# A change to a kernel

A Trainium2 kernel in raw Bass. Each change is traced through the code before it is run; then its result is given, and at the end why.

## The inputs

From the reference program:

~~~python
kernel_name = 'mk_conv_attn_hybrid_d2_conv_nhwc256_r2_672dbb'
~~~

The reference program's inputs, by name, type and shape:

~~~text
x: float32 [4, 32, 32, 128]
L0_conv_v_w: float32 [128, 256]
L0_conv_v_b: float32 [256]
L0_conv_qd_w: float32 [128, 144]
L0_conv_qd_b: float32 [144]
L0_conv_qs_w: float32 [128, 72]
L0_conv_qw_w: float32 [128, 72]
L0_conv_qw_b: float32 [72]
L0_conv_out_w: float32 [256, 128]
L0_conv_out_b: float32 [128]
L0_conv_prior: float32 [1, 1, 1, 1, 9, 2]
L0_conv_dscale: float32 [1, 1, 1, 8, 1, 1]
L1_attn_W_x: float32 [256, 128]
L1_attn_b_x: float32 [256]
L1_attn_W_slice: float32 [32, 32]
L1_attn_b_slice: float32 [32]
L1_attn_W_temp: float32 [1, 32]
L1_attn_b_temp: float32 [1]
L1_attn_W_out: float32 [128, 256]
L1_attn_b_out: float32 [128]
L1_ffn_Wr: float32 [128, 8]
L1_ffn_br: float32 [8]
L1_ffn_ln_g: float32 [8, 128]
L1_ffn_ln_b: float32 [8, 128]
L1_ffn_W1: float32 [8, 128, 512]
L1_ffn_b1: float32 [8, 512]
L1_ffn_W2: float32 [8, 512, 128]
L1_ffn_b2: float32 [8, 128]
~~~

## The kernel

This version passes the check below. Parts that the changes do not touch are left out, as marked.

~~~python
from contextlib import ExitStack
from collections import namedtuple
import concourse.bass as bass
from concourse import mybir
F32 = mybir.dt.float32
I32 = mybir.dt.int32
U32 = mybir.dt.uint32
ALU = mybir.AluOpType
ACT = mybir.ActivationFunctionType
AX = mybir.AxisListType.X
P = 128
B, HH, WW, C = 4, 32, 32, 128
N = HH * WW
NT = N // P
# ... lines 15 to 19 left out
HALF_ROWS = 64
# ... lines 21 to 39 left out
HG, S, DH = 4, 32, 32
LOG_NEG_LOG_EPS = 2.625792
EPS = 1e-5
E, HID = 8, 512
# ... lines 44 to 66 left out
PE_STEPS = {9: ("turn_tn",), 10: ("xpT0",), 11: ("xpT1",), 12: ("temps",), 13: ("xp0",), 15: ("xp1",),
            18: ("logits0",), 19: ("logits1",), 20: ("logits2",), 21: ("logits3",), 23: ("turn_e0",),
            25: ("turn_e1",), 26: ("sums",), 27: ("M",), 28: ("out",), 35: ("turn_xt",), 36: ("router",),
            43: ("ranks",), 44: ("turn_gate",), 45: ("b2",)}
ACT_STEPS = {5: ("std",), 9: ("tnT",), 10: ("xpT0",), 11: ("xpT1",), 18: ("logits0",), 19: ("logits1",),
             20: ("logits2",), 21: ("logits3", "exp0"), 23: ("e0", "exp1"), 25: ("e1",), 27: ("M",),
             31: ("std1",), 35: ("xt",), 36: ("std2",), 38: ("exp",), 44: ("gateT",)}
DVE_STEPS = {3: ("stats",), 6: ("normalise",), 8: ("bout",), 12: ("temps",), 13: ("recip0",), 14: ("xp0",),
             15: ("recip1",), 16: ("xp1",), 18: ("logits0",), 19: ("logits1", "max0"), 20: ("logits2",),
             21: ("logits3", "max1"), 25: ("norms",), 26: ("bdE",), 28: ("add",), 29: ("stats1",),
             32: ("normalise1",), 34: ("stats2",), 36: ("top",), 38: ("normalise2",), 40: ("gates",), 43: ("rows",),
             44: ("columns0",), 45: ("b2",), 46: ("columns1",), 47: ("columns2",)}
# ... lines 79 to 141 left out
def share_of(slot, first, slots, count):
    at = slot - first
    return range(count * at // slots, count * (at + 1) // slots) if 0 <= at < slots else range(0)
def conv_attn_moe(nc, t_in, out):
    x_d = t_in["x"].rearrange("b h w c -> (b h w) c").rearrange("(b t p) c -> b p t c", t=NT, p=P)
    out_d = out.rearrange("b h w c -> (b h w) c").rearrange("(b t p) c -> b p t c", t=NT, p=P)
    with ExitStack() as ctx:
        def sb(name, shape, dt=F32):
            return ctx.enter_context(nc.sbuf_tensor(name, shape, dt))
        def sem(name):
            return ctx.enter_context(nc.semaphore(name))
        s = namedtuple("Events", EVENTS.split())(*[sem(n) for n in EVENTS.split()])
        rows_loaded = (s.rows_even, s.rows_odd)
        values_loaded = (s.values_even, s.values_odd)
        rows_dram = nc.dram_tensor("set_rows", [B, P, G * KINDS * SETS], F32, kind="Internal").ap()
        sorted_dram = nc.dram_tensor("sorted_rows", [ROWS * P, C], F32, kind="Internal").ap()
        expert_dram = nc.dram_tensor("expert_rows", [ROWS * P, C], F32, kind="Internal").ap()
        values_dram = nc.dram_tensor("group_values", [B, G, N, GC], F32, kind="Internal").ap()
        ident = sb("ident", [P, P])
        gn_avg = sb("gn_avg", [P, P])
        head_mask = sb("head_mask", [P, P])
        head_pick = sb("head_pick", [P, P])
        wq = sb("wq", [C, COLS])
        wv = sb("wv", [C, G * GC])
        qbias = sb("qbias", [P, COLS])
        vbias = sb("vbias", [P, G * GC])
        prior_b = sb("prior_b", [P, K, 2])
        dscale_b = sb("dscale_b", [P, G])
        outw = sb("outw", [P, G, C])
        outb_b = sb("outb_b", [P, C])
        boutb_b = sb("boutb_b", [P, C])
        bx_b = sb("bx_b", [P, 256])
        bx_col = sb("bx_col", [P, 2])
        bslice_raw = sb("bslice_raw", [P, 1])
        bslice_col = sb("bslice_col", [P, 1])
        btemp_col = sb("btemp_col", [P, 1])
        wxT = sb("wxT", [C, 256])
        woutT = sb("woutT", [P, 2, C])
        ws_bd = sb("ws_bd", [P, P])
        wt_col = sb("wt_col", [P, 1])
        wt_bd = sb("wt_bd", [P, P])
        wr = sb("wr", [C, E])
        br_b = sb("br_b", [P, E])
        lngT = sb("lngT", [C, E])
# ... lines 186 to 192 stand in the diff
        pos = sb("pos", [P, 2, SET_TILES * K])
        row_i = sb("row_i", [P, 2], I32)
        row_f = sb("row_f", [P, 1])
        pick = sb("pick", [P, NV])
        past = sb("past", [P, NA - 1])
        lane = sb("lane", [P, NA - 2])
        count = sb("count", [P, GRID])
        zeros = sb("zeros", [P, P])
        ones = sb("ones", [P, P])
        earlier = sb("earlier", [P, P])
        before_e = sb("before_e", [P, E, E])
        full_tiles = sb("full_tiles", [P, E])
        x_tok = sb("x_tok", [P, TILES, C])
        rw = sb("rw", [P, 2, KINDS, SETS])
        vd = sb("vd", [P, 2, GRID, GC])
        ysb = sb("ysb", [P, DEPTH, CHUNK, NU, GRID])
        xsb = sb("xsb", [P, DEPTH, CHUNK, NV, GRID])
        asb = sb("asb", [P, GRID, NI, AM])
        osp = sb("osp", [P, 2, NI, NU, NJ * AM])
        REGION = 11776
        region = sb("region", [P, REGION])
        at = [0]
        def part(n):
            at[0] += n
            assert at[0] <= REGION, at[0]
            return region[:, at[0] - n:at[0]]
        xwide = part(N + 8)
        xnorm = xwide[:, 0:N]
        xdiff = part(N)
        v_flat = part(NT * G * GC)
        v_sb = v_flat.rearrange("p (t m) -> p t m", t=NT)
        q_flat = part(4 * QN)[0:SETS, :]
        q_all = q_flat.rearrange("p (q g i a k) -> p q g i a k", q=4, g=G, i=NI, a=NA)
        turn_flat = part(G * KINDS * P)
        turn_in = turn_flat.rearrange("p (g r i n) -> p g r i n", g=G, r=KINDS, i=NI)
        ring_flat = ring[:, :, :, :].rearrange("p r w n -> p (r w n)")
        rowstage = ring_flat[:, 0:G * KINDS * SETS].rearrange("p (g r n) -> p g r n", g=G, r=KINDS)
        row_diff = ring_flat[:, G * KINDS * SETS:G * KINDS * SETS + N]
        stage = picked[:, :, :].rearrange("p m c -> p (m c)")[:, 0:8 * P]
        wx_raw = stage[:, 0:2 * P].rearrange("p (h c) -> p h c", h=2)
        wout_raw = stage[:, 2 * P:4 * P]
        ws_raw = stage[:, 4 * P:5 * P]
        lng = stage[0:E, 5 * P:6 * P]
        lnb = stage[0:E, 6 * P:7 * P]
        b1_raw = stage[0:EJ, 7 * P:8 * P]
        early = asb[:, :, :, :].rearrange("p x i n -> p (x i n)")
        wd_raw = early[:, 0:2 * G * K]
        bd_raw = early[:, 2 * G * K:4 * G * K]
        pos_n = SET_TILES * K
        pos_i = early[:, 4 * G * K:4 * G * K + 2 * pos_n].bitcast(I32).rearrange("p (d n) -> p d n", d=2)
        grid_i = early[:, 4 * G * K + 2 * pos_n:4 * G * K + 2 * pos_n + GRID].bitcast(I32)
        at[0] = 0
        tn_tok = part(NT * C).rearrange("p (t c) -> p t c", t=NT)
        tnT = part(N)
        xpT = part(2 * N).rearrange("p (h n) -> p h n", h=2)
        Slices = namedtuple("Slices", "temp rtemp xp_tok eT e_tok bdE Msb")
        def slices(temp, rtemp, xp_tok, eT, e_tok, bdE, Msb):
            return Slices(temp, rtemp, xp_tok.rearrange("p (t c) -> p t c", t=NT),
                          eT.rearrange("p (h n) -> p h n", h=2), e_tok.rearrange("p (t c) -> p t c", t=NT),
                          bdE.rearrange("p (h n) -> p h n", h=2), Msb.rearrange("p (h n) -> p h n", h=2))
        woven_slices = slices(part(512), part(512), part(NT * 256), part(2 * N), part(NT * 256), part(2 * P), part(2 * P))
        x_flat = xsb[:, :, :, :, :].rearrange("p d s v x -> p (d s v x)")
        y_flat = ysb[:, :, :, :, :].rearrange("p d s u y -> p (d s u y)")
        last_slices = slices(y_flat[:, 0:512], y_flat[:, 512:1024], x_flat[:, 0:2 * N], x_flat[:, 2 * N:4 * N],
                             x_flat[:, 4 * N:6 * N], y_flat[:, 1024:1024 + 2 * P], y_flat[:, 1024 + 2 * P:1024 + 4 * P])
# ... lines 258 to 264 stand in the diff
        row_marks = part(TOP * NT * E).rearrange("p (c t e) -> p c t e", c=TOP, e=E)
        tile_marks = part(E * E).rearrange("p (i e) -> p i e", e=E)
        owner = part(ROWS * E).rearrange("p (i e) -> p i e", e=E)
        owner_col = part(ROWS * HJ * E).rearrange("p (i j e) -> p i j e", j=HJ, e=E)
        assert at[0] <= REGION - ROWS * C - ROWS * P - 2 * HID
        at[0] = REGION - ROWS * C - ROWS * P - 2 * HID
        xsT = part(ROWS * P).rearrange("p (i n) -> p i n", i=ROWS)
        hT = part(2 * HID).rearrange("p (r j n) -> p r j n", r=2, j=HJ)
        rows_in = region[:, REGION - ROWS * C:REGION].rearrange("p (i c) -> p i c", i=ROWS)
        assert at[0] <= REGION - ROWS * C
        last_rows = x_flat[:, 0:ROWS * C].rearrange("p (i c) -> p i c", i=ROWS)
        last_xsT = x_flat[:, ROWS * C:ROWS * (C + P)].rearrange("p (i n) -> p i n", i=ROWS)
        resident = asb[:, :, :, :].rearrange("p x i n -> p (x i n)")[:, 0:E * 2 * HID]\
            .rearrange("p (e w n) -> p e w n", e=E, w=2)
        tail_ring = tuple(buffer.rearrange("p (w n) -> p w n", w=2) for buffer in (
            vd[:, 0, :, :].rearrange("p x c -> p (x c)"), vd[:, 1, :, :].rearrange("p x c -> p (x c)"),
            osp[:, 0, :, :, :].rearrange("p i u n -> p (i u n)")[:, 0:2 * HID],
            osp[:, 1, :, :, :].rearrange("p i u n -> p (i u n)")[:, 0:2 * HID]))
        def rows_of_tile(b, i):
            return rows_in[:, i, :] if b < B - 1 else last_rows[:, i, :]
        def row_chunk(b, q):
            return (rows_in if b < B - 1 else last_rows)[:, CHUNKS[q]:CHUNKS[q + 1], :]
        def turned_rows(b, i):
            return xsT[:, i, :] if b < B - 1 else last_xsT[:, i, :]
        gn_stats = sb("gn_stats", [P, 2, 6])
        gn_mv = sb("gn_mv", [P, 2])
        gn_diff = sb("gn_diff", [P, 1])
        gn_mean = sb("gn_mean", [P, 1])
        gn_spread = sb("gn_spread", [P, 1])
        gn_std = sb("gn_std", [P, 1])
        gn_r = sb("gn_r", [P, 1])
        f_stats = sb("f_stats", [P, NT, 6])
        f_mv = sb("f_mv", [P, NT, 2])
        f_sd = sb("f_sd", [P, NT])
        f_r = sb("f_r", [P, NT])
        norms = sb("norms", [P, NT, 4])
        a_max = sb("a_max", [P, 2])
        a_nmax = sb("a_nmax", [P, 2])
        a_sum = sb("a_sum", [P, 2])
        a_rs = sb("a_rs", [P, 2])
        a_norm = sb("a_norm", [P, 2])
        a_rn = sb("a_rn", [P, 2])
        a_sc = sb("a_sc", [P, 2])
        gate = sb("gate", [P, NT, E])
        gate2 = sb("gate2", [P, NT, E])
        chosen = sb("chosen", [P, TOP, NT, E])
        marks = sb("marks", [P, NT + 1, E])
        by_two = sb("by_two", [P, NT + 2, E])
        by_four = sb("by_four", [P, NT + 4, E])
        tile_count = sb("tile_count", [P, E])
        first_tile = sb("first_tile", [P, E])
        row_f32 = sb("row_f32", [P, TOP * NT])
        row_no = sb("row_no", [P, 2, TOP * NT], U32)
        reached = sb("reached", [P, ROWS, E + 1])
        owner_f = sb("owner_f", [P, ROWS])
        owner_no = sb("owner_no", [P, 2, ROWS], I32)
        scale_col = sb("scale_col", [P, 2, ROWS])
        shift_col = sb("shift_col", [P, 2, ROWS])
        b1_col = sb("b1_col", [P, 2, ROWS, HJ])
        g_w = sb("g_w", [P, 2, TOP, NT])
        rl = sb("rl", [P, NT, E])
        top_v = sb("top_v", [P, NT, 8])
        top_i = sb("top_i", [P, NT, 8], U32)
        top_f = sb("top_f", [P, NT, 2])
        g_d = sb("g_d", [P, NT])
        g_e = sb("g_e", [P, NT])
        g_den = sb("g_den", [P, NT])
        ps = ctx.enter_context(nc.psum_tensor("ps", [P, 8, 512], F32))
        def grid_of(bank):
            return ps[:, bank, 512 - GRID:512]
        def units_of(bank):
            return ps[:, bank + 1, 512 - GRID:512]
        PRODUCT_BANK = (4, 0, 2, 4, 0, 2, 4, 0, 2, 0)
        POSITIONS_MADE, EARLY_CLEAR, TURN_CLEAR, EDGE_CLEAR, ALL_MADE = 9, 10, 13, 14, 22
        def pcol(bank, t):
            return ps[:, bank + t // 4, (t % 4) * P:(t % 4 + 1) * P]
        def two(bank):
            return ps[:, bank:bank + 2, :].rearrange("p a n -> p (a n)")
        def image(b):
            return x_tok[:, b * NT:(b + 1) * NT, :]
        def bank_of(b, use):
            return 6 if b < B - 1 else (4, 2, 0)[use % 3]
        def hidden_bank(b, i):
            return 6 if b < B - 1 else i % 4
        def expert_bank(b, i):
            return 7 if b < B - 1 else 4 + i % 2
        def ring_of(b, i):
            r = i % RING
            return r, b * len(range(r, ROWS, RING)) + i // RING + 1
        def ring_part(b, i, w):
# ... lines 355 to 360 stand in the diff
            return 6 if b else 6 - 2 * h
        def project_bank(ig):
            return 6 if ig < IMAGES_GROUPS - 1 else 4
        def rows_of(ig):
            return rowstage[:, ig, :, :] if ig < 2 else rw[:, ig % 2, :, :]
        def wait_rows(eng, ig):
            if ig < 2:
                eng.wait_ge(s.rows_copied, 1)
            else:
                eng.wait_ge(rows_loaded[ig % 2], 16 * (ig // 2))
        def chunk_of(ch):
            cc = ch % len(CHUNK_SETS)
            return ch // len(CHUNK_SETS), CHUNK_FIRST[cc], CHUNK_SETS[cc]
        def wait_taken(eng, slots):
            eng.wait_ge(s.a_taken, slots - LIFTED[slots])
            if LIFTED[slots]:
                eng.wait_ge(s.a_lifted, LIFTED[slots])
        def first_column(n):
            at = n % GROUP_SLOTS
            return NV * sum(sum(PAIRS, ())[:at]), NV * PAIRS[at // PARTS][at % PARTS]
        def own_wait(eng):
            eng.sem_inc(s.own_wait, 1)
        block = ctx.enter_context(nc.Block())
        loads = {"conv": 0, "rest": 0}
        @block.sync
        def _(sp):
            def load(dst, src, which="rest"):
                loads[which] += 1
                sp.dma_start(dst, src).then_inc(s.weights_loaded if which == "rest" else s.conv_weights_loaded, 16)
            def bc(ap, n, rows=P):
                return ap.rearrange("(o n) -> o n", o=1).broadcast_to([rows, n])
            def load_conv_weights():
                nk = G * K
                load(wd_raw, t_in["L0_conv_qd_w"], "conv")
                load(wq[:, 2 * nk:3 * nk], t_in["L0_conv_qs_w"], "conv")
                load(wq[:, 3 * nk:4 * nk], t_in["L0_conv_qw_w"], "conv")
                load(wv[:, :], t_in["L0_conv_v_w"], "conv")
                load(bd_raw, bc(t_in["L0_conv_qd_b"], 2 * nk), "conv")
                load(prior_b[:, :, :].rearrange("p k d -> p (k d)"),
                     bc(t_in["L0_conv_prior"].rearrange("a b c d k x -> (a b c d k x)"), 2 * K), "conv")
                load(dscale_b[:, :], bc(t_in["L0_conv_dscale"].rearrange("a b c g k x -> (a b c g k x)"), G), "conv")
                load(qbias[:, 3 * nk:4 * nk], bc(t_in["L0_conv_qw_b"], nk), "conv")
                load(outb_b[:, :], bc(t_in["L0_conv_out_b"], C), "conv")
                for j in range(4):
                    load(outw[j * GC:(j + 1) * GC, :, :],
                         t_in["L0_conv_out_w"].rearrange("(g c) o -> c g o", g=G), "conv")
                sp.wait_ge(s.constants_made, EARLY_CLEAR)
                load(vbias[0:1, :], bc(t_in["L0_conv_v_b"], G * GC, 1), "conv")
            def load_other_weights():
                load(wx_raw, t_in["L1_attn_W_x"].rearrange("(h p) c -> p h c", p=P))
                load(wout_raw, t_in["L1_attn_W_out"])
                for h in range(HG):
                    load(ws_raw[h * S:(h + 1) * S, :].rearrange("p (j d) -> p j d", j=HG),
                         t_in["L1_attn_W_slice"].rearrange("g (o d) -> g o d", o=1).broadcast_to([S, HG, DH]))
                load(lng, t_in["L1_ffn_ln_g"])
                load(lnb, t_in["L1_ffn_ln_b"])
                load(b1_raw, t_in["L1_ffn_b1"].rearrange("e (j p) -> (e j) p", p=P))
                load(boutb_b[:, :], bc(t_in["L1_attn_b_out"], C))
                load(bx_b[:, :], bc(t_in["L1_attn_b_x"], 256))
                with nc.allow_non_contiguous_dma(reason="bias columns of a few hundred numbers"):
                    load(bx_col[:, :], t_in["L1_attn_b_x"].rearrange("(h p) -> p h", p=P))
                    for h in range(HG):
                        load(bslice_raw[h * S:(h + 1) * S, :], t_in["L1_attn_b_slice"].rearrange("(p o) -> p o", o=1))
                        load(wt_col[h * S:(h + 1) * S, :], t_in["L1_attn_W_temp"].rearrange("o p -> p o"))
# ... lines 425 to 431 stand in the diff
                  .then_inc(s.rows_zeroed, 16)
            def store_values(b):
                sp.wait_ge(s.columns_biased, COLUMN_STEPS * b + 1)
                sp.wait_ge(s.values_copied, (NT - 1) * (b + 1))
                for g in range(G):
                    sp.dma_start(values_dram[b][g].rearrange("(t p) c -> p t c", p=P),
                                 v_sb[:, :, g * GC:(g + 1) * GC]).then_inc(s.values_stored, 16)
            def store_rows(b):
                sp.wait_ge(s.rows_copied, TURN_STEPS * (b + 1))
                sp.dma_start(rows_dram[b], rowstage.rearrange("p g r n -> p (g r n)")).then_inc(s.rows_stored, 16)
            def load_rows_of(ig):
                b, g = ig // G, ig % G
                if ig == 2 or g == 0:
                    sp.wait_ge(s.rows_stored, 16 * (b + 1))
                if ig >= 4:
                    sp.wait_ge(s.x_away, len(CHUNK_SETS) * (ig - 1))
                    sp.wait_ge(s.y_ready, NU * len(CHUNK_SETS) * (ig - 1))
                sp.dma_start(rw[:, ig % 2, :, :].rearrange("p r n -> p (r n)"),
                             rows_dram[b][:, g * KINDS * SETS:(g + 1) * KINDS * SETS])\
                  .then_inc(rows_loaded[ig % 2], 16)
            def load_values(ig):
                b, g = ig // G, ig % G
                if g == 0:
                    sp.wait_ge(s.values_stored, 16 * G * (b + 1))
                if ig >= 2:
                    sp.wait_ge(s.out_summed, ig - 1)
                for j in range(4):
                    sp.dma_start(vd[j * GRID:(j + 1) * GRID, ig % 2, :, :].rearrange("p x c -> p (x c)"),
                                 values_dram[b][g].rearrange("(y x) c -> y (x c)", x=GRID))\
                      .then_inc(values_loaded[ig % 2], 16)
            def store_image(b):
                sp.wait_ge(s.rows_added, TOP * NT * (b + 1))
                sp.dma_start(out_d[b], image(b)).then_inc(s.image_stored, 16)
            def load_weights(b, i):
                r, fills = ring_of(b, i)
                if i == 0:
                    sp.wait_ge(s.tiles_ready, b + 1)
                if i >= RING:
                    sp.wait_ge(s.expert_summed, ROWS * b + i - RING + 1)
                elif b:
                    sp.wait_ge(s.expert_summed, ROWS * b)
                e = sp.value_load(owner_no[0:1, b % 2, i:i + 1], min_val=0, max_val=E - 1)
                sp.dma_start(ring_part(b, i, 0), t_in["L1_ffn_W1"][bass.ds(e, 1), :, :].rearrange("e d h -> d (e h)"))\
                  .then_inc(ring_loaded[r], 16)
                sp.dma_start(ring_part(b, i, 1).rearrange("p (j d) -> p j d", j=HJ),
                             t_in["L1_ffn_W2"][bass.ds(e, 1), :, :].rearrange("e (j p) d -> p (e j) d", p=P))\
                  .then_inc(ring_loaded[r], 16)
            def load_experts():
                sp.wait_ge(s.out_summed, IMAGES_GROUPS)
                for e in range(E):
                    sp.dma_start(resident[:, e, 0, :], t_in["L1_ffn_W1"][e]).then_inc(s.experts_resident, 16)
                    sp.dma_start(resident[:, e, 1, :].rearrange("p (j d) -> p j d", j=HJ),
                                 t_in["L1_ffn_W2"][e].rearrange("(j p) d -> p j d", p=P))\
# ... lines 485 to 543 left out
        def _(pl):
            pl.memset(ident[:, :], 0.0).then_inc(s.constants_made, 1)
            pl.memset(gn_avg[:, :], 1.0 / GN_GROUP).then_inc(s.constants_made, 1)
            pl.wait_ge(s.constants_made, 2)
            pl.affine_select(out=ident[:, :], in_=ident[:, :], compare_op=ALU.not_equal, fill=1.0, base=0,
# ... lines 549 to 568 left out
            for u in range(NU):
                other = slice((1 - u) * NV * K, (2 - u) * NV * K)
                pl.memset(turn_in[:, :, 2 + u, :, other], 0.0).then_inc(s.constants_made, 1)
            pl.memset(xwide[:, N:N + 8], 0.0).then_inc(s.constants_made, 1)
# ... lines 573 to 653 left out
        def _(pe):
            later_steps = [later for slot in range(SLOTS) for later in prep_steps(PE_PREP, slot)]
            def prepare(b, step):
# ... lines 657 to 662 left out
                if step == 0:
                    pe.wait_ge(s.x_first_loaded if b == 0 else s.x_rest_loaded, 16 if b == 0 else 16 * (B - 1))
                    for t in range(NT):
                        last = pe.transpose(pcol(6, t), x_tok[:, b * NT + t, :], ident[:, :])
# ... lines 667 to 698 left out
                else:
# ... lines 700 to 702 left out
                    for m in range(2 * KINDS):
                        g, r = 2 * h + m // KINDS, m % KINDS
                        last = pe.transpose(ps[:, turn_bank(b, h) + m // KINDS, r * SETS:(r + 1) * SETS],
                                            turn_in[0:SETS, g, r, :, :].rearrange("p i n -> p (i n)"),
                                            ident[0:SETS, 0:SETS])
# ... lines 708 to 713 left out
            def turn_weights():
                pe.wait_ge(s.weights_loaded, 16 * loads["rest"])
                pe.wait_ge(s.group_std, 2)
                for h in range(2):
                    pe.transpose(ps[:, 6, h * P:(h + 1) * P], wx_raw[:, h, :], ident[:, :])
                    last = pe.transpose(ps[:, 6, (2 + h) * P:(3 + h) * P], wout_raw[:, h * P:(h + 1) * P], ident[:, :])
                last.then_inc(s.weights_turned, 1)
                pe.transpose(ps[:, 7, 0:P], ws_raw, ident[:, :])
                pe.transpose(ps[:, 7, P:P + E], lng, ident[0:E, 0:E])
                pe.transpose(ps[:, 7, P + E:P + 2 * E], lnb, ident[0:E, 0:E])
                pe.transpose(ps[:, 7, 2 * P:2 * P + EJ], b1_raw, ident[0:EJ, 0:EJ]).then_inc(s.ffn_turned, 1)
            def products(n):
# ... lines 726 to 729 left out
                for q in range(pairs):
                    for j in range(NJ):
                        col = (before + q) * NJ + j
                        for i in range(NI):
                            rows = slice(HALF_ROWS * i, HALF_ROWS * i + HALF_ROWS)
                            last = pe.matmul(ps[64 * j:64 * j + 64, bank + i, NV * GRID * q:NV * GRID * (q + 1)],
                                             ysb[rows, ch % DEPTH, col, :, :].rearrange("p u y -> p (u y)"),
                                             xsb[rows, ch % DEPTH, col, :, :].rearrange("p v x -> p (v x)"),
# ... lines 738 to 740 left out
            def contract(ig):
# ... lines 742 to 744 left out
                for k in range(xs):
                    for d in range(4):
                        for j in range(4):
                            rows, jc = slice(32 * j, 32 * j + 32), (j + d) % 4
                            x = jc * xs + k
                            last = pe.matmul(ps[32 * jc:32 * jc + 32, j, 0:NI * AM], vd[rows, ig % 2, x, :],
                                             asb[rows, x, :, :].rearrange("p i n -> p (i n)"),
                                             start=(k == 0), stop=(k == xs - 1), skip_group_check=True)
                last.then_inc(s.out_summed, 1)
            def project(ig):
                pe.wait_ge(s.out_copied, 4 * (ig + 1))
                for t in range(NT):
                    last = pe.matmul(pcol(project_bank(ig), t), osp[:, ig % 2, t // 4, t // 2 % 2, t % 2 * P:(t % 2 + 1) * P],
# ... lines 758 to 821 left out
            def attend(b, step):
                woven = b < B - 1
                if step == "turn_tn":
# ... lines 825 to 830 left out
                    for t in range(NT):
                        last = pe.transpose(pcol(bank_of(b, 0), t), tn_tok[:, t, :], ident[:, :])
                    last.then_inc(s.tn_turned, 1)
                elif step in ("xpT0", "xpT1"):
# ... lines 835 to 838 left out
                    for c in range(2):
                        last = pe.matmul(ps[:, bank_of(b, 1 + h) + c, :], wxT[:, h * P:(h + 1) * P],
                                         tnT[:, c * 512:(c + 1) * 512], start=True, stop=True)
                    last.then_inc(s.xpT_summed, 1)
                elif step == "temps":
                    pe.wait_ge(s.xpT_copied, 2 * b + 2)
                    for i in range(4):
                        h, c = i // 2, i % 2
                        last = pe.matmul(ps[32 * i:32 * i + 32, bank_of(b, 3), :],
# ... lines 848 to 850 left out
                elif step in ("xp0", "xp1"):
# ... lines 852 to 857 left out
                    for t in range(4):
                        last = pe.matmul(ps[:, bank_of(b, 4 + half) + t // 2, (t % 2) * 256:(t % 2 + 1) * 256],
# ... lines 860 to 862 left out
                elif step[:-1] == "logits":
# ... lines 864 to 876 left out
                    bank = bank_of(b, 6 + i)
# ... lines 878 to 880 left out
                elif step in ("turn_e0", "turn_e1"):
# ... lines 882 to 888 left out
                    for t in range(NT):
                        last = pe.transpose(pcol(bank_of(b, 10 + h), t), own(b).eT[:, h, t * P:(t + 1) * P], ident[:, :])
                    last.then_inc(s.e_turned, 1)
                elif step == "sums":
                    pe.wait_ge(s.e_copied, 2 * b + 2)
                    for h in range(2):
                        for t in range(NT):
                            last = pe.matmul(ps[:, bank_of(b, 12), h * P:(h + 1) * P], own(b).xp_tok[:, t, h * P:(h + 1) * P],
                                             own(b).e_tok[:, t, h * P:(h + 1) * P], start=(t == 0), stop=(t == NT - 1))
                    last.then_inc(s.slice_sums, 1)
                elif step == "M":
                    pe.wait_ge(s.bdE_done, b + 1)
                    for h in range(2):
                        last = pe.matmul(ps[:, bank_of(b, 13), h * P:(h + 1) * P], own(b).bdE[:, h, :], woutT[:, h, :],
                                         start=True, stop=True)
                    last.then_inc(s.M_summed, 1)
                elif step == "out":
                    pe.wait_ge(s.M_copied, 2 * b + 2)
                    for t in range(NT):
                        for h in range(2):
                            last = pe.matmul(pcol(bank_of(b, 14), t), own(b).eT[:, h, t * P:(t + 1) * P], own(b).Msb[:, h, :],
                                             start=(h == 0), stop=(h == 1))
                    last.then_inc(s.attn_out, 1)
                elif step == "turn_xt":
                    pe.wait_ge(s.en_chain, 4 * b + 3)
                    pe.wait_ge(s.attn_added, b + 1)
                    for t in range(NT):
                        last = pe.transpose(pcol(bank_of(b, 15), t), tn_tok[:, t, :], ident[:, :])
                    last.then_inc(s.xt_turned, 1)
                elif step == "router":
                    pe.wait_ge(s.xt_copied, b + 1)
                    for t in range(NT):
                        last = pe.matmul(ps[:, bank_of(b, 17), t * E:(t + 1) * E], xtT[:, t * P:(t + 1) * P], wr[:, :],
                                         start=True, stop=True)
                    last.then_inc(s.router_summed, 1)
                elif step == "ranks":
                    pe.wait_ge(s.gate_done, b + 1)
                    pe.wait_ge(s.sort_consts, 6)
                    bank = bank_of(b, 16)
                    pe.matmul(ps[:, bank, 0:(NT + 1) * E], ones[:, :], by_two[:, 1:NT + 2, :].rearrange("p t e -> p (t e)"),
                              start=True, stop=False, skip_group_check=True)
                    pe.matmul(ps[:, bank, 0:NT * E], earlier[:, :], marks[:, 1:NT + 1, :].rearrange("p t e -> p (t e)"),
                              start=False, stop=True, skip_group_check=True).then_inc(s.ranks_summed, 1)
                elif step == "turn_gate":
                    if woven:
# ... lines 934 to 948 stand in the diff
                pe.wait_ge(s.b2_added, b + 1)
                if q == 0 and b == B - 1:
                    pe.wait_ge(s.hidden_ready, ROWS * b)
                    pe.wait_ge(s.expert_copied, ROWS * b)
                elif q >= 2:
                    pe.wait_ge(s.tiles_scaled, TURNS * b + q - 1)
                for i in range(4 * q, min(4 * q + 4, ROWS)):
                    last = pe.transpose(ps[:, 6 + q % 2, i % 4 * P:(i % 4 + 1) * P], rows_of_tile(b, i), ident[:, :])
                last.then_inc(s.tiles_turned, 1)
            def hidden(b, i):
                if b < B - 1:
                    r, fills = ring_of(b, i)
                    pe.wait_ge(ring_loaded[r], 32 * fills)
                    pe.wait_ge(s.tiles_scaled, TURNS * (b + 1))
                    if i:
                        pe.wait_ge(s.hidden_ready, ROWS * b + i)
                else:
                    pe.wait_ge(s.tail_weights_copied, i + 1)
                    pe.wait_ge(s.tiles_scaled, TURNS * b + i // 4 + 1)
                    if i >= 4:
                        pe.wait_ge(s.hidden_ready, ROWS * b + i - 3)
                for j in range(HJ):
                    last = pe.matmul(ps[:, hidden_bank(b, i), j * P:(j + 1) * P], ring_part(b, i, 0)[:, j * P:(j + 1) * P],
                                     turned_rows(b, i), start=True, stop=True)
                last.then_inc(s.hidden_summed, 1)
            def finish(b, i):
                pe.wait_ge(s.hidden_ready, ROWS * b + i + 1)
                if b < B - 1:
                    if i:
                        pe.wait_ge(s.expert_copied, ROWS * b + i)
                elif i >= 2:
                    pe.wait_ge(s.expert_copied, ROWS * b + i - 1)
                for j in range(HJ):
                    last = pe.matmul(ps[:, expert_bank(b, i), 0:C], hT[:, i % 2, j, :],
                                     ring_part(b, i, 1)[:, j * P:(j + 1) * P], start=(j == 0), stop=(j == HJ - 1))
                last.then_inc(s.expert_summed, 1)
            def tile(b, i):
                if i < ROWS:
                    hidden(b, i)
                if i:
                    finish(b, i - 1)
            def work(b, slot):
                for step in PE_STEPS.get(slot, ()):
                    attend(b, step)
# ... lines 993 to 1046 left out
        def _(act):
            act.wait_ge(s.small_constants, 1)
            def prepare(b, step):
                if step == 0:
                    act.wait_ge(s.x_transposed, b + 1)
                    act.activation(xnorm, two(6), ACT.Copy).then_inc(s.x_copied, 1)
# ... lines 1053 to 1055 left out
                elif step < COLUMN + NT:
# ... lines 1057 to 1060 left out
                    act.activation(v_sb[:, c, :], ps[:, prep_bank(b, c) + 1, 0:G * GC], ACT.Copy)\
# ... lines 1062 to 1071 left out
                else:
# ... lines 1073 to 1079 left out
                    act.activation(rowstage[:, 2 * h:2 * h + 2, :, :].rearrange("p g r n -> p g (r n)"),
                                   ps[:, bank:bank + 2, 0:KINDS * SETS], ACT.Copy).then_inc(s.rows_copied, 1)
            def turn_weights():
                act.wait_ge(s.weights_turned, 1)
                act.activation(wxT[:, :], ps[:, 6, 0:256], ACT.Copy).then_inc(s.turned_copied, 1)
                act.activation(woutT[:, :, :].rearrange("p h c -> p (h c)"), ps[:, 6, 256:512], ACT.Copy)\
                   .then_inc(s.turned_copied, 1)
                act.wait_ge(s.ffn_turned, 1)
                act.activation(lnbT[:, :], ps[:, 7, P + E:P + 2 * E], ACT.Copy).then_inc(s.ln_cols_copied, 1)
                act.activation(lngT[:, :], ps[:, 7, P:P + E], ACT.Copy).then_inc(s.ln_cols_copied, 1)
                act.activation(ws_bd[:, :], ps[:, 7, 0:P], ACT.Copy).then_inc(s.ln_cols_copied, 1)
                act.activation(b1_turned[:, :], ps[:, 7, 2 * P:2 * P + EJ], ACT.Copy).then_inc(s.ln_cols_copied, 1)
# ... lines 1092 to 1100 left out
            def spread_out(ig):
# ... lines 1102 to 1104 left out
                for m in range(4):
                    j, u = m // 2, m % 2
                    act.activation(osp[:, ig % 2, :, u, :].rearrange("p i (q r) -> p i q r", r=NA)
                                   [:, :, :, NV * j:NV * j + NV],
                                   ps[:, m, 0:NI * AM].rearrange("p (i q v) -> p i q v", i=NI, v=NV),
                                   ACT.Copy).then_inc(s.out_copied, 1)
            def lift(n):
# ... lines 1112 to 1114 left out
                act.activation(asb[:, :, :, first:first + m].rearrange("p x i m -> p i x m"),
                               ps[:, bank:bank + 2, 0:GRID * m].rearrange("p i (m x) -> p i x m", x=GRID),
                               ACT.Copy).then_inc(s.a_lifted, 1)
            def attend(b, step):
                if step == "std":
                    act.wait_ge(s.ln_stats, b + 1)
                    act.activation(f_sd[:, :], f_mv[:, :, 1], ACT.Sqrt, bias=eps_col[:, :]).then_inc(s.ln_std, 1)
                elif step == "tnT":
                    act.wait_ge(s.tn_turned, b + 1)
                    act.activation(tnT, two(bank_of(b, 0)), ACT.Copy).then_inc(s.tnT_copied, 1)
                elif step in ("xpT0", "xpT1"):
                    h = int(step[-1])
                    act.wait_ge(s.xpT_summed, 2 * b + h + 1)
                    act.activation(xpT[:, h, :], two(bank_of(b, 1 + h)), ACT.Identity, bias=bx_col[:, h:h + 1])\
                       .then_inc(s.xpT_copied, 1)
                elif step[:-1] == "logits":
                    i = int(step[-1])
                    h, c = i // 2, i % 2
                    act.wait_ge(s.logits_summed, 4 * b + i + 1)
                    if b and i == 0 and b < B - 1:
                        act.wait_ge(s.expert_stored, 16 * 3 * b)
                    act.activation(own(b).eT[:, h, c * 512:(c + 1) * 512], ps[:, bank_of(b, 6 + i), :], ACT.Identity,
                                   bias=bslice_col[:, :]).then_inc(s.logits_biased, 1)
                elif step in ("exp0", "exp1"):
                    soften(b, int(step[-1]))
                elif step in ("e0", "e1"):
                    h = int(step[-1])
                    act.wait_ge(s.e_turned, 2 * b + h + 1)
                    act.activation(own(b).e_tok[:, :, h * P:(h + 1) * P],
                                   two(bank_of(b, 10 + h)).rearrange("p (t c) -> p t c", t=NT),
                                   ACT.Copy).then_inc(s.e_copied, 1)
                elif step == "M":
                    act.wait_ge(s.M_summed, b + 1)
                    act.wait_ge(s.scale_done, b + 1)
                    for h in range(2):
                        act.activation(own(b).Msb[:, h, :], ps[:, bank_of(b, 13), h * P:(h + 1) * P], ACT.Copy,
                                       scale=a_sc[:, h:h + 1]).then_inc(s.M_copied, 1)
                elif step == "std1":
                    act.wait_ge(s.en_stats1, b + 1)
                    act.activation(f_sd[:, :], norms[:, :, 1], ACT.Sqrt, bias=eps_col[:, :]).then_inc(s.en_std1, 1)
                elif step == "std2":
                    act.wait_ge(s.en_stats2, b + 1)
                    act.activation(f_sd[:, :], norms[:, :, 3], ACT.Sqrt, bias=eps_col[:, :]).then_inc(s.en_std2, 1)
                elif step == "xt":
                    act.wait_ge(s.xt_turned, b + 1)
                    act.activation(xtT, two(bank_of(b, 15)), ACT.Copy).then_inc(s.xt_copied, 1)
                elif step == "exp":
                    act.wait_ge(s.router_chain, (2 * NT + 2) * (b + 1))
                    act.activation(g_e[:, :], g_d[:, :], ACT.Exp).then_inc(s.exp_ready, 1)
# ... lines 1164 to 1170 stand in the diff
                act.activation(own(b).eT[:, h, :], own(b).eT[:, h, :], ACT.Exp, bias=a_nmax[:, h:h + 1],
                               accum_out=a_sum[:, h:h + 1]).then_inc(s.exp_done, 1)
            def gelu(b, i):
                act.wait_ge(s.hidden_summed, ROWS * b + i + 1)
                act.wait_ge(s.columns_ready, b + 1)
                if i >= 2:
                    act.wait_ge(s.expert_summed, ROWS * b + i - 1)
                for j in range(HJ):
                    last = act.activation(hT[:, i % 2, j, :], ps[:, hidden_bank(b, i), j * P:(j + 1) * P], ACT.Gelu,
                                          bias=b1_col[:, b % 2, i, j:j + 1])
                last.then_inc(s.hidden_ready, 1)
            def work(b, slot):
                for step in ACT_STEPS.get(slot, ()):
                    attend(b, step)
                for i in tile_of(b, slot):
                    if i < ROWS:
                        gelu(b, i)
            def side(b, slot):
                if b == 0:
                    for image_no, step in prep_steps(ACT_PREP, slot):
                        prepare(image_no, step)
                    if slot == TURN_SLOT:
                        turn_weights()
                for b_, at in (works(b, slot) if b < B else tail_works(slot)):
                    work(b_, at)
            for _, step in ACT_PREP:
                if step < TURN + 2 or step == SCALE:
                    prepare(0, step)
            act.wait_ge(s.small_constants, 7)
            for ch in range(2):
                x_edges(ch)
                for v in range(NV):
                    x_ramp(ch, v)
                prepare(0, TURN + 2 + ch)
            for n in range(LAST):
                ch, part_no = n // PARTS, n % PARTS
                side(n // SLOTS, n % SLOTS)
                if ch + 2 < ALL_CHUNKS:
                    if part_no == 0:
                        x_edges(ch + 2)
                        x_ramp(ch + 2, 0)
                    else:
                        x_ramp(ch + 2, 1)
                        x_ramp(ch + 2, 2)
# ... lines 1215 to 1222 left out
        def _(dve):
# ... lines 1224 to 1272 left out
            def prepare(b, step):
# ... lines 1274 to 1295 left out
                elif step == 20:
                    dve.tensor_copy(row_diff[:, 0:WW], xnorm[:, 0:WW])
                    chain(s.differenced, dve.tensor_tensor(row_diff[:, WW:N], xnorm[:, WW:N], xnorm[:, 0:N - WW],
# ... lines 1299 to 1305 left out
                elif step == 16:
                    dve.tensor_tensor(image(b), image(b), outb_b[:, :].rearrange("p (o c) -> p o c", o=1)
                                      .broadcast_to([P, NT, C]), ALU.add).then_inc(s.out_bias_added, 1)
# ... lines 1309 to 1356 left out
            def edge_weights(b, d):
# ... lines 1358 to 1362 left out
                for u in range(NU):
                    half = slice(u * NV * K, (u + 1) * NV * K)
# ... lines 1365 to 1412 left out
            def attend(b, step):
# ... lines 1414 to 1434 left out
                elif step == "bout":
                    dve.wait_ge(s.tile_normalised, b + 1)
                    dve.tensor_tensor(img, img, boutb_b[:, :].rearrange("p (o c) -> p o c", o=1)
                                      .broadcast_to([P, NT, C]), ALU.add).then_inc(s.bout_added, 1)
                elif step == "temps":
                    dve.wait_ge(s.temps_summed, b + 1)
                    chain(s.scale_chain, dve.tensor_scalar(own(b).temp, ps[:, bank_of(b, 3), :], btemp_col[:, :], -0.4,
# ... lines 1442 to 1447 left out
                elif step in ("xp0", "xp1"):
                    half = int(step[-1])
                    dve.wait_ge(s.xp_summed, 2 * b + half + 1)
                    dve.tensor_tensor(own(b).xp_tok[:, 4 * half:4 * half + 4, :],
                                      two(bank_of(b, 4 + half)).rearrange("p (t c) -> p t c", t=4),
                                      bx_b[:, :].rearrange("p (o c) -> p o c", o=1).broadcast_to([P, 4, 256]),
                                      ALU.add).then_inc(s.xp_copied, 1)
                elif step[:-1] == "logits":
# ... lines 1456 to 1459 left out
                    dve.tensor_tensor(half, half, ps[:, bank_of(b, 6 + i) + 1, :], ALU.mult).then_inc(s.logits_done, 1)
# ... lines 1461 to 1474 left out
                elif step == "bdE":
                    dve.wait_ge(s.slice_sums, b + 1)
                    dve.tensor_tensor(own(b).bdE, ps[:, bank_of(b, 12), 0:256].rearrange("p (h n) -> p h n", h=2),
                                      head_mask[:, :].rearrange("p (o n) -> p o n", o=1).broadcast_to([P, 2, P]),
                                      ALU.mult).then_inc(s.bdE_done, 1)
                elif step == "add":
                    dve.wait_ge(s.attn_out, b + 1)
                    dve.wait_ge(s.bout_added, b + 1)
                    dve.tensor_tensor(img, img, two(bank_of(b, 14)).rearrange("p (t c) -> p t c", t=NT), ALU.add)\
# ... lines 1484 to 1522 left out
                elif step == "rows":
# ... lines 1524 to 1526 left out
                elif step == "b2":
                    dve.wait_ge(s.b2_summed, b + 1)
                    dve.tensor_tensor(img, img, two(bank_of(b, 19)).rearrange("p (t c) -> p t c", t=NT), ALU.add)\
                       .then_inc(s.b2_added, 1)
            def find_top(b):
                RC = 2 * NT + 2
                dve.wait_ge(s.router_summed, b + 1)
                chain(s.router_chain, dve.tensor_tensor(
                    rl[:, :, :], ps[:, bank_of(b, 17), 0:NT * E].rearrange("p (t e) -> p t e", e=E),
# ... lines 1536 to 1547 left out
            def find_gates(b):
# ... lines 1549 to 1565 left out
                dve.tensor_tensor(gate[:, :, :], chosen[:, 0, :, :], along(g_w[:, b % 2, 0, :], E), ALU.mult)
                chain(s.gate_chain, dve.tensor_tensor(gate2[:, :, :], chosen[:, 1, :, :], along(g_w[:, b % 2, 1, :], E),
                                                      ALU.mult), 8 * b + 8)
                dve.tensor_tensor(gate[:, :, :], gate[:, :, :], gate2[:, :, :], ALU.add).then_inc(s.gate_done, 1)
            def find_rows(b):
                RC = 9
                sums = ps[:, bank_of(b, 16), 0:(NT + 1) * E].rearrange("p (t e) -> p t e", e=E)
# ... lines 1573 to 1625 left out
            def copy_rows(b, i):
                dve.wait_ge(s.expert_summed, ROWS * b + i + 1)
                dve.tensor_copy(rows_of_tile(b, i), ps[:, expert_bank(b, i), 0:C]).then_inc(s.expert_copied, 1)
# ... lines 1629 to 1716 left out
~~~

## The check

Each version is built for the chip and then run in the instruction-level simulator with its race detector on. The run must end, and the outputs must be finite and agree with the reference within bounds. A version can fail by a data race, a semaphore race, a deadlock, NaN or inf, wrong values, a read of memory that it has not written, or a refusal by the build. The simulator fills memory that was never written with NaN and refuses most reads of bytes that still belong to an earlier tile.

## Change 1, to the kernel above

~~~diff
--- before.py
+++ after.py
@@ -186,7 +186,7 @@
         lnbT = sb("lnbT", [C, E])
         b1_turned = sb("b1_turned", [P, EJ])
         ring = sb("ring", [P, RING, 2, HID])
-        b2 = sb("b2", [E, C])
+        b2 = sb("b2", [P, C])
         picked = sb("picked", [P, TOP * NT, C])
         eps_col = sb("eps_col", [P, 1])
         width_col = sb("width_col", [P, 1])
@@ -258,7 +258,7 @@
         def own(b):
             return woven_slices if b < B - 1 else last_slices
         at[0] = 0
-        gateT = part(N)[0:E, :]
+        gateT = part(N)[:, 0:NT // 4 * P].rearrange("p (h n) -> p h n", n=P)
         xn_tok = part(NT * C).rearrange("p (t c) -> p t c", t=NT)
         xtT = part(N)
         row_base = part(NT * E).rearrange("p (t e) -> p t e", e=E)
@@ -355,6 +355,9 @@
             return ring[:, i % RING, w, :] if b < B - 1 else tail_ring[i % RING][:, w, :]
         ring_loaded = (s.ring_0, s.ring_1, s.ring_2, s.ring_3)
         tiles_loaded = (s.tiles_loaded_0, s.tiles_loaded_1, s.tiles_loaded_2)
+        def gate_strip(t):
+            j = (2 * t + t // 4) % 4
+            return slice(32 * j, 32 * j + E), t % 4 // 2
         def prep_bank(b, c):
             return 6 if b else 6 - 2 * (c % 2)
         def turn_bank(b, h):
@@ -425,7 +428,8 @@
                 load(btemp_col[:, :], bc(t_in["L1_attn_b_temp"], 1))
                 load(wr[:, :], t_in["L1_ffn_Wr"])
                 load(br_b[:, :], bc(t_in["L1_ffn_br"], E))
-                load(b2[:, :], t_in["L1_ffn_b2"])
+                for j in range(4):
+                    load(b2[32 * j:32 * j + E, :], t_in["L1_ffn_b2"])
                 sp.wait_ge(s.sort_consts, 5)
                 sp.dma_start(sorted_dram.rearrange("(i p) c -> p i c", p=P),
                              zeros[:, :].rearrange("p (o c) -> p o c", o=1).broadcast_to([P, ROWS, C]))\
@@ -934,15 +938,15 @@
                         pe.wait_ge(s.slots_ready, b + 1)
                     bank = bank_of(b, 18)
                     for t in range(NT):
-                        last = pe.transpose(ps[0:E, bank + t // 4, (t % 4) * P:(t % 4 + 1) * P], gate[:, t, :],
-                                            ident[:, :])
+                        rows, h = gate_strip(t)
+                        last = pe.matmul(ps[rows, bank, h * P:(h + 1) * P], gate[:, t, :], ident[:, :], start=True, stop=True)
                     last.then_inc(s.gate_turned, 1)
                 elif step == "b2":
                     pe.wait_ge(s.gateT_copied, b + 1)
                     pe.wait_ge(s.slots_ready, b + 1)
-                    for t in range(NT):
-                        last = pe.matmul(pcol(bank_of(b, 19), t), gateT[:, t * P:(t + 1) * P], b2[:, :],
-                                         start=True, stop=True)
+                    for t in (0, 4, 1, 5, 2, 6, 3, 7):
+                        rows, h = gate_strip(t)
+                        last = pe.matmul(pcol(bank_of(b, 19), t), gateT[rows, h, :], b2[rows, :], start=True, stop=True)
                     last.then_inc(s.b2_summed, 1)
             def turn_rows(b, q):
                 pe.wait_ge(tiles_loaded[q // 2], 16 * (b + 1))
@@ -1164,7 +1168,7 @@
                 elif step == "gateT":
                     bank = bank_of(b, 18)
                     act.wait_ge(s.gate_turned, b + 1)
-                    act.activation(gateT, ps[0:E, bank:bank + 2, :].rearrange("p a n -> p (a n)"), ACT.Copy)\
+                    act.activation(gateT, ps[:, bank, 0:NT // 4 * P].rearrange("p (h n) -> p h n", n=P), ACT.Copy)\
                        .then_inc(s.gateT_copied, 1)
             def soften(b, h):
                 act.wait_ge(s.max_done, 2 * b + h + 1)
~~~

### Trace

1. Hunks, in order.
 - `b2` grows from `[E, C]` to `[P, C]`.
 - `gateT` becomes region columns 0:256 on all partitions, viewed `[P, 2, 128]`.
 - `gate_strip(t)` is new and returns a partition slice and a half h.
 - The `b2` load becomes four DMAs on `weights_loaded`.
 - `turn_gate` uses matmuls against `ident` into one bank, where eight transposes went into two.
 - `b2` runs in the order 0,4,1,5,2,6,3,7, with K = 8 operands at partitions 32j.
 - The ACT `gateT` copy reads `ps[:, bank, 0:256]` on all partitions.

2. Is `gate_strip` one-to-one? j = (2t + t//4) % 4 and h = t%4//2. t=0: (0,0). t=1: (2,0). t=2: (0,1). t=3: (2,1). t=4: (1,0). t=5: (3,0). t=6: (1,1). t=7: (3,1). The eight pairs are distinct, so no block overwrites another.

3. Space and load of `b2`. An SBUF tensor of fewer partitions already reserves its bytes on all partitions, and both versions take 512 bytes per partition. The loads write partitions 32j..32j+7 for j = 0..3, and the reads use `b2[rows, :]` with the same slices. Each `load` adds to `loads["rest"]`, so three more loads raise the target of `pe.wait_ge(s.weights_loaded, 16 * loads["rest"])` by 48 and the increments by 48. That wait stands before `turn_weights` on PE, ahead of every `b2` matmul. Other users of this count are in left-out lines.

4. `turn_gate` arithmetic. lhsT is `gate[:, t, :]` [128, 8] and rhs is `ident` [128, 128], so the output is gate^T, [8, 128], at partitions 32j..32j+7 and columns 128h..128h+127. Start partitions 0/32/64/96 are legal column tiles. Contraction covers all 128 rows, so this is not a split into row tiles; the Trainium skill lets different column tiles write disjoint partitions of one bank. For t=2 in strip 0 after t=0, `start=True` clears the bank's bits in quadrant 0 but not the data, and nothing accumulates later. The t=0 block keeps its values.

5. Does the ACT copy read unwritten PSUM? It reads partitions 8..31 of each quadrant as well. For b < 3, `bank_of(b, 18)` is 6. Bank 6 was filled on all 128 partitions by `pcol(6, t)` transposes and by `turn_xt`. For b = 3, 18 % 3 = 0 gives bank 4, and `turn_xt` (15 % 3 = 0, bank 4) filled banks 4 and 5. The extra rows hold old finite numbers. They land in `gateT` rows that no matmul reads, because `gateT[rows, h, :]` takes only eight rows per strip.

6. Is the wider ACT read ordered against DVE? In woven images the `ranks` result also lies in bank 6, which DVE reads through `sums`. `turn_gate` waits `slots_ready` there, though its increment is in left-out lines. In the last image `ranks` is in bank 2 and the router in bank 0, both away from bank 4. The next PE writer is `b2`, which waits `gateT_copied, b + 1`. ACT itself waits `gate_turned, b + 1`, attached to the last matmul, and PE matmuls complete in order.

7. `gateT` bytes. Old use: partitions 0..7, columns 0..1023. New use: partitions 0..127, columns 0..255. The aliases at these columns are `tn_tok` and `xnorm`, each on all partitions, so whatever orders their lifetimes against the old rows involves the same instructions. `turn_xt`, the last printed reader of `tn_tok`, precedes `turn_gate` on PE, and `gate_turned` carries that to ACT. Shapes: PSUM `[P, 256]` viewed `[P, 2, 128]` matches `gateT`.

8. `b2` values. For t, lhsT [8, 128] comes from strip j, half h, and rhs [8, 128] from the copy of b2 in the same partitions. The product is gate_t @ b2, [128, 128], at `pcol(bank_of(b, 19), t)`. All eight token tiles are covered once, and columns and values agree with the old version.

9. What does K = 8 at different strips do on the array? Operands starting at 0, 32, 64 and 96 put the matmuls in four row tiles. With B = `bank_of(b, 19)`, the output is in bank B + t//4, on all 128 partitions:
 - t=0: row tile 0, bank B, columns 0:128.
 - t=4: row tile 1, bank B+1.
 - t=1: row tile 2, bank B, columns 128:256.
 - t=5: row tile 3, bank B+1.
 - t=2: row tile 0, bank B.
 - t=6: row tile 1, bank B+1.
 - t=3: row tile 2, bank B.
 - t=7: row tile 3, bank B+1.
 
 For b = 0, B is 6; for b = 3, 19 % 3 = 1 gives B = 2.

10. Can t=0 and t=1 be in flight together? The Trainium skill states that matmuls of different row tiles run concurrently, starting about 4 ns apart, while a stream of 128 columns takes over 50 ns. One matmul, t=4, lies between, so t=1 starts well inside t=0. Both write bank B in all four quadrants. The same skill's PSUM page says that different row tiles may not access one bank at once, that software must synchronise them, and that the result is `PSUM_COLLISION` or wrong sums. Disjoint columns do not help, since the rule is by bank and quadrant.

11. Does anything order the pair? No wait stands inside the `for t in (0, 4, 1, 5, 2, 6, 3, 7)` loop, and the only increment is on the last matmul. Queue order gives in-order start and end, not separation. The interleave keeps immediate neighbours in different banks, but four row tiles on two banks still leave tiles 0 and 2 sharing B, and 1 and 3 sharing B+1.

12. Comparison with printed multi-row-tile code. `products` writes `bank + i` for row half i, and `contract` writes `ps[..., j, ...]` for row strip j. Each row tile there has its own bank among its concurrent neighbours. The old `b2` used partitions 0..7 only, one row tile, so it was serial. The new loop is the first printed place where two row tiles share a bank.

13. Weighing. Values, loads, lifetimes and shapes close. The remaining fault is the unordered pair t=0/t=1 (and t=4/t=5) in one bank from different row tiles, met first at `b2` of image 0. It should appear as a PSUM bank conflict. Doubt remains over whether the detector models overlap between row tiles; if it does not, the numbers would agree and the version would pass. The forecast is a race report.

Verdict before the run: it fails with a data race (chance of passing: 36 in 100).

### Result

The version failed with a data race.

~~~text
PsumBankConflict: PSUM bank conflict (core 0): PE WRITE(ps) and the earlier PE WRITE(ps) both use PSUM bank 6, partitions 0-31, and nothing orders them: the earlier instruction is PE instruction #4145 and engine PE is only synchronized with PE instructions through #4124. PSUM collision: two Tensor Engine matmuls from different row tiles (stationary operands at SBUF partitions 0 and 64, tiling mode 32x128) write the same PSUM bank quadrant (partitions 0-127 and 0-127) without ordering. The PE array runs different row tiles of one tiling mode concurrently; on trn2 this is NRT error 1004 (PSUM_COLLISION) at 4 or more fp32 columns per matmul and silently wrong sums at 1-2 columns.
Prior Instruction I-7700 :  PE Matmult wait:S[slots_ready]>=1 out=[dt.float32@ps_set+3072:[[4096, 128], [1, 128]]] in=[dt.float32@b2_set:[[128, 8], [1, 128]], dt.float32@region_set:[[11776, 8], [1, 128]]] start_tensor_calc=True stop_tensor_calc=True tile_size=(32, 128) tile_position=(0, 0) 
Current Instruction I-7702 :  PE Matmult out=[dt.float32@ps_set+3200:[[4096, 128], [1, 128]]] in=[dt.float32@b2_set+8192:[[128, 8], [1, 128]], dt.float32@region_set+753664:[[11776, 8], [1, 128]]] start_tensor_calc=True stop_tensor_calc=True tile_size=(32, 128) tile_position=(64, 0) 
~~~

## Trying a fix

Steps 10 and 11 found it: I-7700 (t=0, partition 0) and I-7702 (t=1, partition 64) write bank 6 unordered. Images before the last have two output banks, so a repair needs one row tile per bank: strip t // 4, without new waits. Pair t=4/t=5 goes too.

~~~diff
--- before.py
+++ after.py
@@ -259,5 +259,5 @@
             return woven_slices if b < B - 1 else last_slices
         at[0] = 0
-        gateT = part(N)[:, 0:NT // 4 * P].rearrange("p (h n) -> p h n", n=P)
+        gateT = part(N)[:, 0:NT // 2 * P].rearrange("p (h n) -> p h n", n=P)
         xn_tok = part(NT * C).rearrange("p (t c) -> p t c", t=NT)
         xtT = part(N)
@@ -357,6 +357,6 @@
         tiles_loaded = (s.tiles_loaded_0, s.tiles_loaded_1, s.tiles_loaded_2)
         def gate_strip(t):
-            j = (2 * t + t // 4) % 4
-            return slice(32 * j, 32 * j + E), t % 4 // 2
+            j = t // 4
+            return slice(32 * j, 32 * j + E), t % 4
         def prep_bank(b, c):
             return 6 if b else 6 - 2 * (c % 2)
@@ -429,5 +429,5 @@
                 load(wr[:, :], t_in["L1_ffn_Wr"])
                 load(br_b[:, :], bc(t_in["L1_ffn_br"], E))
-                for j in range(4):
+                for j in range(2):
                     load(b2[32 * j:32 * j + E, :], t_in["L1_ffn_b2"])
                 sp.wait_ge(s.sort_consts, 5)
@@ -1169,5 +1169,5 @@
                     bank = bank_of(b, 18)
                     act.wait_ge(s.gate_turned, b + 1)
-                    act.activation(gateT, ps[:, bank, 0:NT // 4 * P].rearrange("p (h n) -> p h n", n=P), ACT.Copy)\
+                    act.activation(gateT, ps[:, bank, 0:NT // 2 * P].rearrange("p (h n) -> p h n", n=P), ACT.Copy)\
                        .then_inc(s.gateT_copied, 1)
             def soften(b, h):
~~~

Tokens t=0..3 use row tile 0 and bank B, t=4..7 row tile 32 and bank B+1, so no two row tiles share a bank. The gate blocks fill 512 columns, exactly one bank, which turn_xt filled before on all partitions. New risks are the wider copy over region columns 256:512, whose aliases already span all partitions, and the last image, which the failed run never reached. Both look small. Chance of passing: 86 in 100.

The patched version passed the check.

The pass confirms that one row tile per output bank removes the conflict; the patched version was not run on a chip. The patch cures the fault and adds no wait. It gives up two of the four strips and two copies of `b2`, and the `gateT` copy reads 512 columns per partition where change 1 had 256. The one try tested all four hunks together.

## Why change 1 failed

The deciding rule stands in both the message and the Trainium skill's PSUM page: different row tiles of one tiling mode may not write one bank and quadrant at once, and queue order does not separate them. Before the change all eight `b2` matmuls took their operands from partitions 0..7, one row tile.

A chip would be harmed too: at 128 fp32 columns, above the stated 4, the skill reports error 1004 as measured on trn2.

The trace in hindsight. The forecast was right, and steps 9 to 11 decided it. The open doubt of step 13, whether the detector models overlap between row tiles, is settled: it does.

Step 3 on other users of `loads["rest"]` and step 6 on the `slots_ready` increment rest on left-out lines, and step 7 assumes that the old lifetime ordering carries over to the wider partitions. Step 6 also calls `b2` the next PE writer after the ACT read. That is false for the last image: the read is of bank 4 there, and `b2` writes banks 2 and 3. The printed later writer of bank 4 is `finish`, which follows `b2` on PE and so comes after its wait for `gateT_copied`. The failed run stopped in image 0. The patched version ran to the end with the wider partitions kept and the columns doubled, and nothing was reported against any of these. Neither the trace nor the runs showed a second fault.

To carry over. When small-K matmuls are spread over start partitions 0, 32, 64 and 96, tabulate row tile against PSUM bank and 32-partition quadrant for all matmuls of one tiling mode that no wait on an earlier one's completion and no explicit drain separates, and require that each bank and quadrant belongs to one row tile. Alternating banks between immediate neighbours is not enough when four row tiles share two banks.
